# A change to a kernel

A Trainium2 kernel in raw Bass. Each change is traced through the code before it is run; then its result is given, and at the end why.

## The kernel

This version passes the check below.

~~~python
from contextlib import ExitStack
import numpy as np
import concourse.bass as bass
from concourse import mybir
P = 128
QUAD = 32
TILES_PER_PAIR = 2
CHUNK = 4
GROUP = 4
GROUPS_PER_UNIT = 16
def dlrm_tower(nc, table, dense, ids, W1, b1, W2, b2, W3, out):
    fp32, int32 = mybir.dt.float32, mybir.dt.int32
    ALU, ACT = mybir.AluOpType, mybir.ActivationFunctionType
    B, F = ids.shape
    D = dense.shape[1]
    N1, N2 = W2.shape
    V = F + 1
    KT = -(-F // 4)
    last_rows = (F - 4 * (KT - 1)) * QUAD
    PAIRS = B // (P * TILES_PER_PAIR)
    NS = P * TILES_PER_PAIR
    UNITS = P // (GROUP * GROUPS_PER_UNIT)
    CHUNKS = -(-V // CHUNK)
    C1, C2 = N1 // P, N2 // P
    first_pair_row = D + F
    last_dense_row = first_pair_row + F * (F - 1) // 2
    DMA = 16
    evacs = [(CHUNKS + 1) // 2, CHUNKS // 2]
    with ExitStack() as ctx:
        def sb(name, shape, dt=fp32):
            return ctx.enter_context(nc.sbuf_tensor(name, shape, dt))
        def sem(name):
            return ctx.enter_context(nc.semaphore(name))
        ids_sb = sb("ids_sb", [P, TILES_PER_PAIR, F], int32)
        rows = sb("rows", [P, TILES_PER_PAIR, V, D])
        vecs_t = sb("vecs_t", [D, TILES_PER_PAIR, P, QUAD])
        dense_t = sb("dense_t", [D, NS])
        dots = sb("dots", [P, KT, NS])
        h1 = sb("h1", [P, C1, NS])
        h2 = sb("h2", [P, C2, NS])
        y = sb("y", [1, B])
        w_dots = sb("w_dots", [P, KT, N1])
        w_dense = sb("w_dense", [D, 2, N1])
        w2 = sb("w2", [P, C1, N2])
        w3 = sb("w3", [P, C2])
        bias1 = sb("bias1", [P, C1])
        bias2 = sb("bias2", [P, C2])
        ident = sb("ident", [P, P])
        chunk_ps = [ctx.enter_context(nc.psum_tensor(f"chunk_ps{b}", [P, CHUNK, P], fp32)) for b in range(2)]
        gram_ps = ctx.enter_context(nc.psum_tensor("gram_ps", [P, GROUPS_PER_UNIT, P], fp32))
        mlp_ps = [ctx.enter_context(nc.psum_tensor(f"mlp_ps{b}", [P, 2, NS], fp32)) for b in range(2)]
        ids_landed = [sem(f"ids_landed{h}") for h in range(TILES_PER_PAIR)]
        dense_landed = [sem(f"dense_landed{h}") for h in range(TILES_PER_PAIR)]
        rows_landed = [sem(f"rows_landed{h}") for h in range(TILES_PER_PAIR)]
        gathers_begun = sem("gathers_begun")
        weights_landed = sem("weights_landed")
        w_dots_zeroed = sem("w_dots_zeroed")
        w_dense_landed = sem("w_dense_landed")
        w_dense_summed = sem("w_dense_summed")
        ident_zeroed = sem("ident_zeroed")
        ident_ready = sem("ident_ready")
        pads_zeroed = sem("pads_zeroed")
        transposed = [sem(f"transposed{b}") for b in range(2)]
        chunk_moved = [sem(f"chunk_moved{b}") for b in range(2)]
        gram_ready = sem("gram_ready")
        dots_moved = [sem(f"dots_moved{e}") for e in range(2)]
        layer1_ready = [sem(f"layer1_ready{b}") for b in range(2)]
        h1_ready = [sem(f"h1_ready{b}") for b in range(2)]
        layer2_ready = [sem(f"layer2_ready{b}") for b in range(2)]
        h2_ready = [sem(f"h2_ready{b}") for b in range(2)]
        y_ps_ready = sem("y_ps_ready")
        y_moved = sem("y_moved")
        out_written = sem("out_written")
        ids_of = ids.rearrange("(i h p) f -> i h p f", h=TILES_PER_PAIR, p=P)
        dense_of = dense.rearrange("(i h p) d -> i h p d", h=TILES_PER_PAIR, p=P)
        def slot_used(i, h):
            return (i * TILES_PER_PAIR + h - TILES_PER_PAIR + 1) * evacs[0]
        def move_chunk(engine_copy, b, c, h):
            n = min(CHUNK, V - CHUNK * c)
            if c == CHUNKS - 1:
                engine_copy(dense_t[:, h * P:(h + 1) * P], chunk_ps[b][:, n - 1, :])
            return engine_copy(vecs_t[:, h, :, CHUNK * c:CHUNK * c + n].rearrange("d s v -> d v s"),
                               chunk_ps[b][:, 0:n, :])
        def move_dots(engine_copy, blocks, h, u):
            at = h * P + u * GROUP * GROUPS_PER_UNIT
            for s in blocks:
                for q in range(4):
                    n = len(range(q, F, 4))
                    last = engine_copy(
                        dots[q * QUAD:(q + 1) * QUAD, 0:n, at + s:at + GROUP * GROUPS_PER_UNIT:GROUP]
                        .rearrange("f k g -> f g k"),
                        gram_ps[s * QUAD:(s + 1) * QUAD, :, s * F + q:(s + 1) * F:4])
            return last
        block = ctx.enter_context(nc.Block())
        @block.sync
        def _(sp):
            for h in range(TILES_PER_PAIR):
                sp.dma_start(ids_sb[:, h, :], ids_of[0, h]).then_inc(ids_landed[h], DMA)
                sp.dma_start(rows[:, h, F, :], dense_of[0, h]).then_inc(dense_landed[h], DMA)
            with sp.Fori(1, PAIRS) as i:
                for h in range(TILES_PER_PAIR):
                    sp.wait_ge(rows_landed[h], i * (F * DMA))
                    sp.dma_start(ids_sb[:, h, :], ids_of[bass.ds(i, 1), h].rearrange("o p f -> (o p) f")).then_inc(ids_landed[h], DMA)
                    sp.wait_ge(transposed[0], slot_used(i, h))
                    sp.dma_start(rows[:, h, F, :], dense_of[bass.ds(i, 1), h].rearrange("o p d -> (o p) d")).then_inc(dense_landed[h], DMA)
            sp.wait_ge(y_moved, PAIRS)
            sp.dma_start(out.rearrange("b o -> o b"), y[:], allow_slow_non_contiguous=True).then_inc(out_written, DMA)
            sp.wait_ge(out_written, DMA)
        @block.gpsimd
        def _(pool):
            nc.gpsimd.memset(ident[:], 0.0).then_inc(ident_zeroed, 1)
            pool.wait_ge(ident_zeroed, 1)
            nc.gpsimd.affine_select(out=ident[:], in_=ident[:], compare_op=ALU.not_equal, fill=1.0,
                                    base=0, pattern=[[-1, P]], channel_multiplier=1).then_inc(ident_ready, 1)
            def gather(h):
                for f in range(F):
                    nc.gpsimd.indirect_dma_start(
                        out=rows[:, h, f, :], out_offset=None, in_=table[f],
                        in_offset=bass.IndirectOffsetOnAxis(ap=ids_sb[:, h, f:f + 1], axis=0),
                    ).then_inc(rows_landed[h], DMA)
            for h in range(TILES_PER_PAIR):
                pool.wait_ge(ids_landed[h], DMA)
                gather(h)
            with pool.Fori(1, PAIRS) as i:
                for h in range(TILES_PER_PAIR):
                    pool.wait_ge(ids_landed[h], (i + 1) * DMA)
                    pool.wait_ge(transposed[0], slot_used(i, h))
                    pool.sem_inc(gathers_begun, 1)
                    gather(h)
        @block.scalar
        def _(act):
            def copy(out_ap, in_ap):
                return nc.scalar.activation(out_ap, in_ap, ACT.Copy)
            act.dma_start(w_dense[:, 0, :], W1[0:D, :]).then_inc(w_dense_landed, DMA)
            act.dma_start(w_dense[:, 1, :], W1[last_dense_row:last_dense_row + D, :]).then_inc(w_dense_landed, DMA)
            act.dma_start(w2[:], W2.rearrange("(c p) n -> p c n", p=P)).then_inc(weights_landed, DMA)
            act.dma_start(w3[:], W3.rearrange("(c p) o -> p (c o)", p=P), allow_slow_non_contiguous=True).then_inc(weights_landed, DMA)
            act.dma_start(bias1[:], b1.rearrange("(c p) -> p c", p=P), allow_slow_non_contiguous=True).then_inc(weights_landed, DMA)
            act.dma_start(bias2[:], b2.rearrange("(c p) -> p c", p=P), allow_slow_non_contiguous=True).then_inc(weights_landed, DMA)
            act.wait_ge(w_dots_zeroed, 1)
            row = first_pair_row
            for g in range(F - 1):
                at, n = (g % 4) * QUAD, F - 1 - g
                act.dma_start(w_dots[at + g + 1:at + F, g // 4, :], W1[row:row + n, :]).then_inc(weights_landed, DMA)
                row += n
            for q in range(4):
                at, n = q * QUAD + F, len(range(q, F, 4))
                act.dma_start(w_dots[at:at + 1, 0:n, :],
                              W1[D + q:D + F:4, :].rearrange("(o k) n -> o k n", o=1)).then_inc(weights_landed, DMA)
            with act.Fori(0, PAIRS) as i:
                for h in range(TILES_PER_PAIR):
                    for c in range(1, CHUNKS, 2):
                        act.wait_ge(transposed[1], (i * TILES_PER_PAIR + h) * evacs[1] + c // 2 + 1)
                        move_chunk(copy, 1, c, h).then_inc(chunk_moved[1], 1)
                    for u in range(UNITS):
                        act.wait_ge(gram_ready, (i * TILES_PER_PAIR + h) * UNITS + u + 1)
                        move_dots(copy, (2, 3), h, u).then_inc(dots_moved[1], 1)
                act.wait_ge(layer1_ready[1], i + 1)
                for c in range(2, 4):
                    last = nc.scalar.activation(h1[:, c, :], mlp_ps[1][:, c - 2, :], ACT.Relu, bias=bias1[:, c:c + 1])
                last.then_inc(h1_ready[1], 1)
                act.wait_ge(layer2_ready[1], i + 1)
                nc.scalar.activation(h2[:, 1, :], mlp_ps[1][:, 0, :], ACT.Relu, bias=bias2[:, 1:2]).then_inc(h2_ready[1], 1)
        @block.vector
        def _(dve):
            nc.vector.memset(w_dots[:], 0.0).then_inc(w_dots_zeroed, 1)
            nc.vector.memset(vecs_t[:, :, :, V:QUAD], 0.0).then_inc(pads_zeroed, 1)
            dve.wait_ge(w_dense_landed, 2 * DMA)
            nc.vector.tensor_tensor(w_dense[:, 0, :], w_dense[:, 0, :], w_dense[:, 1, :], ALU.add).then_inc(w_dense_summed, 1)
            dve.wait_ge(weights_landed, (4 + F - 1 + 4) * DMA)
            with dve.Fori(0, PAIRS) as i:
                for h in range(TILES_PER_PAIR):
                    for c in range(0, CHUNKS, 2):
                        dve.wait_ge(transposed[0], (i * TILES_PER_PAIR + h) * evacs[0] + c // 2 + 1)
                        move_chunk(nc.vector.tensor_copy, 0, c, h).then_inc(chunk_moved[0], 1)
                    for u in range(UNITS):
                        dve.wait_ge(gram_ready, (i * TILES_PER_PAIR + h) * UNITS + u + 1)
                        move_dots(nc.vector.tensor_copy, (0, 1), h, u).then_inc(dots_moved[0], 1)
                dve.wait_ge(layer1_ready[0], i + 1)
                for c in range(2):
                    last = nc.vector.tensor_scalar(h1[:, c, :], mlp_ps[0][:, c, :], bias1[:, c:c + 1], 0.0, ALU.add, ALU.max)
                last.then_inc(h1_ready[0], 1)
                dve.wait_ge(layer2_ready[0], i + 1)
                nc.vector.tensor_scalar(h2[:, 0, :], mlp_ps[0][:, 0, :], bias2[:, 0:1], 0.0, ALU.add, ALU.max).then_inc(h2_ready[0], 1)
                dve.wait_ge(y_ps_ready, i + 1)
                nc.vector.tensor_scalar(y[:, bass.ds(i * NS, NS)], mlp_ps[0][0:1, 1, :], 1.0, None, ALU.mult).then_inc(y_moved, 1)
        @block.tensor
        def _(pe):
            pe.wait_ge(ident_ready, 1)
            pe.wait_ge(pads_zeroed, 1)
            pe.wait_ge(w_dense_summed, 1)
            pe.wait_ge(weights_landed, (4 + F - 1 + 4) * DMA)
            with pe.Fori(0, PAIRS) as i:
                for h in range(TILES_PER_PAIR):
                    tile = i * TILES_PER_PAIR + h
                    pe.wait_ge(rows_landed[h], (i + 1) * (F * DMA))
                    pe.wait_ge(dense_landed[h], (i + 1) * DMA)
                    for c in range(CHUNKS):
                        b = c % 2
                        if c >= 2:
                            pe.wait_ge(chunk_moved[b], tile * evacs[b] + c // 2)
                        for v in range(CHUNK * c, min(V, CHUNK * (c + 1))):
                            last = nc.tensor.transpose(chunk_ps[b][:, v - CHUNK * c, :], rows[:, h, v, :], ident[:])
                        last.then_inc(transposed[b], 1)
                    for b in range(2):
                        pe.wait_ge(chunk_moved[b], tile * evacs[b] + evacs[b])
                    for u in range(UNITS):
                        if (h, u) != (0, 0):
                            for e in range(2):
                                pe.wait_ge(dots_moved[e], tile * UNITS + u)
                        for n in range(GROUPS_PER_UNIT):
                            at = (u * GROUPS_PER_UNIT + n) * GROUP
                            last = nc.tensor.matmul(
                                gram_ps[:, n, 0:GROUP * F].rearrange("p (s g) -> p s g", s=GROUP),
                                vecs_t[:, h, at:at + GROUP, :].rearrange("d s v -> d (s v)"),
                                vecs_t[:, h, at:at + GROUP, 0:F], start=True, stop=True)
                        last.then_inc(gram_ready, 1)
                for e in range(2):
                    pe.wait_ge(dots_moved[e], (i + 1) * (TILES_PER_PAIR * UNITS))
                for c in range(C1):
                    to, cols = mlp_ps[c // 2][:, c % 2, :], slice(c * P, (c + 1) * P)
                    nc.tensor.matmul(to, w_dense[:, 0, cols], dense_t[:], start=True, stop=False)
                    for k in range(KT):
                        n = last_rows if k == KT - 1 else P
                        last = nc.tensor.matmul(to, w_dots[0:n, k, cols], dots[0:n, k, :], start=False, stop=(k == KT - 1))
                    if c % 2:
                        last.then_inc(layer1_ready[c // 2], 1)
                for b in range(2):
                    pe.wait_ge(h1_ready[b], i + 1)
                for m in range(C2):
                    for c in range(C1):
                        last = nc.tensor.matmul(mlp_ps[m][:, 0, :], w2[:, c, m * P:(m + 1) * P], h1[:, c, :],
                                                start=(c == 0), stop=(c == C1 - 1))
                    last.then_inc(layer2_ready[m], 1)
                for b in range(2):
                    pe.wait_ge(h2_ready[b], i + 1)
                for m in range(C2):
                    last = nc.tensor.matmul(mlp_ps[0][0:1, 1, :], w3[:, m:m + 1], h2[:, m, :],
                                            start=(m == 0), stop=(m == C2 - 1))
                last.then_inc(y_ps_ready, 1)
def kernel(**inputs):
    import concourse.bacc as bacc
    from concourse.bass_utils import run_bass_kernel_spmd
    nc = bacc.Bacc("TRN2", target_bir_lowering=False, num_devices=1)
    arrays, aps = {}, {}
    for name, a in inputs.items():
        a = np.ascontiguousarray(a)
        arrays[f"in_{name}"] = a
        aps[name] = nc.dram_tensor(f"in_{name}", a.shape, mybir.dt.from_np(a.dtype), kind="ExternalInput").ap()
    B, F = inputs["ids"].shape
    out = nc.dram_tensor("out_y", (B, 1), mybir.dt.float32, kind="ExternalOutput").ap()
    dlrm_tower(nc, [aps[f"tbl_{f}"] for f in range(F)], aps["r_dense_features"], aps["ids"],
               aps["W_top1"], aps["b_top1"], aps["W_top2"], aps["b_top2"], aps["W_top3"], out)
    return run_bass_kernel_spmd(nc, [arrays], core_ids=[0]).results[0]["out_y"]
~~~

## The check

Each version is built for the chip and then run in the instruction-level simulator with its race detector on. The run must end, and the outputs must be finite and agree with the reference within bounds. A version can fail by a data race, a semaphore race, a deadlock, NaN or inf, wrong values, a read of memory that it has not written, or a refusal by the build. The simulator fills memory that was never written with NaN and refuses most reads of bytes that still belong to an earlier tile.

## Change 1, to the kernel above

~~~diff
--- before.py
+++ after.py
@@ -4,12 +4,31 @@
 from concourse import mybir
 P = 128
 QUAD = 32
-TILES_PER_PAIR = 2
+TILES = 2
 CHUNK = 4
 GROUP = 4
 GROUPS_PER_UNIT = 16
-def dlrm_tower(nc, table, dense, ids, W1, b1, W2, b2, W3, out):
-    fp32, int32 = mybir.dt.float32, mybir.dt.int32
+ROWS_AT_MOST = 1024
+SLOTS = 4
+ON_CHIP = (9, 14, 15, 16, 24, 25)
+CHUNK_VECTORS = [[0, 1, 2, 3], [4, 5, 6, 7], [10, 11, 12, 13], [17, 18, 19, 20], [21, 22, 23], [8, 26]]
+DOT_BLOCKS = {0: (0,), 1: (1, 2, 3)}
+STEPS = [("transpose 0", 0), ("transpose 0", 1), ("layer 1", 0), ("look up", 0), ("transpose 0", 2), ("look up", 1),
+         ("layer 1", 1), ("look up", 2), ("transpose 0", 3), ("look up", 3), ("transpose 0", 4), ("layer 1", 2),
+         ("look up", 4), ("transpose 0", 5), ("look up", 5), ("gram", 0)] \
+    + [("transpose 1", n) for n in range(6)] \
+    + [("gram", 1), ("layer 1", 3), ("gram", 2), ("layer 2", 0), ("gram", 3), ("layer 3", 0)]
+DMA = 16
+def runs_of(vectors):
+    runs = []
+    for n, v in enumerate(vectors):
+        if runs and v == runs[-1][0] + runs[-1][1]:
+            runs[-1][1] += 1
+        else:
+            runs.append([v, 1, n])
+    return runs
+def dlrm_tower(nc, table, dense, ids, ids_t, W1, b1, W2, b2, W3, out):
+    fp32, fp32r, int32 = mybir.dt.float32, mybir.dt.float32r, mybir.dt.int32
     ALU, ACT = mybir.AluOpType, mybir.ActivationFunctionType
     B, F = ids.shape
     D = dense.shape[1]
@@ -17,25 +36,43 @@
     V = F + 1
     KT = -(-F // 4)
     last_rows = (F - 4 * (KT - 1)) * QUAD
-    PAIRS = B // (P * TILES_PER_PAIR)
-    NS = P * TILES_PER_PAIR
+    NS = P * TILES
+    PAIRS = B // NS
     UNITS = P // (GROUP * GROUPS_PER_UNIT)
-    CHUNKS = -(-V // CHUNK)
     C1, C2 = N1 // P, N2 // P
     first_pair_row = D + F
     last_dense_row = first_pair_row + F * (F - 1) // 2
-    DMA = 16
-    evacs = [(CHUNKS + 1) // 2, CHUNKS // 2]
+    WEIGHT_DMAS = 4 + (F - 1) + 4
+    gathered = [f for f in range(F) if f not in ON_CHIP]
+    sources = gathered + [F]
+    G, X = len(gathered), len(ON_CHIP)
+    TR = table[ON_CHIP[0]].shape[0]
+    M = ROWS_AT_MOST // P
+    TP = TR // M
+    assert all(table[f].shape[0] == TR for f in ON_CHIP) and TP * M == TR
+    CHUNKS = len(CHUNK_VECTORS)
+    assert sorted(sum(CHUNK_VECTORS, [])) == sources
+    fills = [step for step in STEPS if step[0] in ("look up", "transpose 0", "transpose 1")]
+    PER_BANK = len(fills) // 2
+    assert len(fills) == X + 2 * CHUNKS == 2 * PER_BANK
+    def fill_no(kind, n):
+        at = fills.index((kind, n))
+        return at % 2, at // 2
     with ExitStack() as ctx:
         def sb(name, shape, dt=fp32):
             return ctx.enter_context(nc.sbuf_tensor(name, shape, dt))
         def sem(name):
             return ctx.enter_context(nc.semaphore(name))
-        ids_sb = sb("ids_sb", [P, TILES_PER_PAIR, F], int32)
-        rows = sb("rows", [P, TILES_PER_PAIR, V, D])
-        vecs_t = sb("vecs_t", [D, TILES_PER_PAIR, P, QUAD])
-        dense_t = sb("dense_t", [D, NS])
-        dots = sb("dots", [P, KT, NS])
+        ids_sb = sb("ids_sb", [P, SLOTS, F], int32)
+        rows = sb("rows", [P, SLOTS, len(sources), D])
+        ids_wide = sb("ids_wide", [TP, X, NS], int32)
+        row_id = sb("row_id", [TP, M], int32)
+        onehot = sb("onehot", [TP, 2, M, NS], fp32r)
+        table_hi = sb("table_hi", [TP, X, M, D], fp32r)
+        table_lo = sb("table_lo", [TP, X, M, D], fp32r)
+        vecs = sb("vecs", [D, NS, QUAD])
+        dense_t = sb("dense_t", [D, 2, NS])
+        dots = sb("dots", [P, 2, KT, NS])
         h1 = sb("h1", [P, C1, NS])
         h2 = sb("h2", [P, C2, NS])
         y = sb("y", [1, B])
@@ -46,63 +83,114 @@
         bias1 = sb("bias1", [P, C1])
         bias2 = sb("bias2", [P, C2])
         ident = sb("ident", [P, P])
-        chunk_ps = [ctx.enter_context(nc.psum_tensor(f"chunk_ps{b}", [P, CHUNK, P], fp32)) for b in range(2)]
+        staging = [dots[0:TP, 1, 0:M * D // NS, :], h1[0:TP, 0:M * D // NS, :]]
+        fill_ps = [ctx.enter_context(nc.psum_tensor(f"fill_ps{b}", [P, CHUNK, P], fp32)) for b in range(2)]
         gram_ps = ctx.enter_context(nc.psum_tensor("gram_ps", [P, GROUPS_PER_UNIT, P], fp32))
         mlp_ps = [ctx.enter_context(nc.psum_tensor(f"mlp_ps{b}", [P, 2, NS], fp32)) for b in range(2)]
-        ids_landed = [sem(f"ids_landed{h}") for h in range(TILES_PER_PAIR)]
-        dense_landed = [sem(f"dense_landed{h}") for h in range(TILES_PER_PAIR)]
-        rows_landed = [sem(f"rows_landed{h}") for h in range(TILES_PER_PAIR)]
+        looked_up = [fill_ps[b][:].rearrange("d v s -> d (v s)")[:, 0:NS] for b in range(2)]
+        ids_landed = [sem(f"ids_landed{s}") for s in range(SLOTS)]
+        dense_landed = [sem(f"dense_landed{s}") for s in range(SLOTS)]
+        rows_landed = [sem(f"rows_landed{s}") for s in range(SLOTS)]
         gathers_begun = sem("gathers_begun")
+        ids_wide_landed = sem("ids_wide_landed")
+        table_landed = [sem(f"table_landed{s}") for s in range(2)]
+        table_hi_ready = sem("table_hi_ready")
+        table_lo_ready = sem("table_lo_ready")
         weights_landed = sem("weights_landed")
         w_dots_zeroed = sem("w_dots_zeroed")
         w_dense_landed = sem("w_dense_landed")
         w_dense_summed = sem("w_dense_summed")
         ident_zeroed = sem("ident_zeroed")
         ident_ready = sem("ident_ready")
+        row_id_ready = sem("row_id_ready")
         pads_zeroed = sem("pads_zeroed")
-        transposed = [sem(f"transposed{b}") for b in range(2)]
-        chunk_moved = [sem(f"chunk_moved{b}") for b in range(2)]
+        onehot_ready = sem("onehot_ready")
+        filled = [sem(f"filled{b}") for b in range(2)]
+        moved = [sem(f"moved{b}") for b in range(2)]
         gram_ready = sem("gram_ready")
         dots_moved = [sem(f"dots_moved{e}") for e in range(2)]
-        layer1_ready = [sem(f"layer1_ready{b}") for b in range(2)]
-        h1_ready = [sem(f"h1_ready{b}") for b in range(2)]
-        layer2_ready = [sem(f"layer2_ready{b}") for b in range(2)]
-        h2_ready = [sem(f"h2_ready{b}") for b in range(2)]
+        layer1_ready = sem("layer1_ready")
+        h1_ready = sem("h1_ready")
+        layer2_ready = sem("layer2_ready")
+        h2_ready = sem("h2_ready")
         y_ps_ready = sem("y_ps_ready")
         y_moved = sem("y_moved")
         out_written = sem("out_written")
-        ids_of = ids.rearrange("(i h p) f -> i h p f", h=TILES_PER_PAIR, p=P)
-        dense_of = dense.rearrange("(i h p) d -> i h p d", h=TILES_PER_PAIR, p=P)
-        def slot_used(i, h):
-            return (i * TILES_PER_PAIR + h - TILES_PER_PAIR + 1) * evacs[0]
-        def move_chunk(engine_copy, b, c, h):
-            n = min(CHUNK, V - CHUNK * c)
-            if c == CHUNKS - 1:
-                engine_copy(dense_t[:, h * P:(h + 1) * P], chunk_ps[b][:, n - 1, :])
-            return engine_copy(vecs_t[:, h, :, CHUNK * c:CHUNK * c + n].rearrange("d s v -> d v s"),
-                               chunk_ps[b][:, 0:n, :])
-        def move_dots(engine_copy, blocks, h, u):
+        ids_of = ids.rearrange("(q s p) f -> q s p f", s=SLOTS, p=P)
+        dense_of = dense.rearrange("(q s p) d -> q s p d", s=SLOTS, p=P)
+        def run_pairs(engine, pair):
+            pair(0, 0, False)
+            pair(0, 1, True)
+            with engine.Fori(1, PAIRS // 2) as q:
+                for p in range(2):
+                    pair(q, p, True)
+        def before(q, p):
+            return (q, 0) if p else (q - 1, 1)
+        def move_fill(copy, b, kind, n, p):
+            if kind == "look up":
+                return copy(vecs[:, :, ON_CHIP[n]], looked_up[b])
+            h = int(kind[-1])
+            for f, m, at in runs_of(CHUNK_VECTORS[n]):
+                last = copy(vecs[:, h * P:(h + 1) * P, f:f + m].rearrange("d s v -> d v s"), fill_ps[b][:, at:at + m, :])
+                if f + m == V:
+                    last = copy(dense_t[:, p, h * P:(h + 1) * P], fill_ps[b][:, at + m - 1, :])
+            return last
+        def move_dots(copy, blocks, p, h, u):
             at = h * P + u * GROUP * GROUPS_PER_UNIT
             for s in blocks:
-                for q in range(4):
-                    n = len(range(q, F, 4))
-                    last = engine_copy(
-                        dots[q * QUAD:(q + 1) * QUAD, 0:n, at + s:at + GROUP * GROUPS_PER_UNIT:GROUP]
+                for r in range(4):
+                    n = len(range(r, F, 4))
+                    last = copy(
+                        dots[r * QUAD:(r + 1) * QUAD, p, 0:n, at + s:at + GROUP * GROUPS_PER_UNIT:GROUP]
                         .rearrange("f k g -> f g k"),
-                        gram_ps[s * QUAD:(s + 1) * QUAD, :, s * F + q:(s + 1) * F:4])
+                        gram_ps[s * QUAD:(s + 1) * QUAD, :, s * F + r:(s + 1) * F:4])
             return last
         block = ctx.enter_context(nc.Block())
         @block.sync
         def _(sp):
-            for h in range(TILES_PER_PAIR):
-                sp.dma_start(ids_sb[:, h, :], ids_of[0, h]).then_inc(ids_landed[h], DMA)
-                sp.dma_start(rows[:, h, F, :], dense_of[0, h]).then_inc(dense_landed[h], DMA)
-            with sp.Fori(1, PAIRS) as i:
-                for h in range(TILES_PER_PAIR):
-                    sp.wait_ge(rows_landed[h], i * (F * DMA))
-                    sp.dma_start(ids_sb[:, h, :], ids_of[bass.ds(i, 1), h].rearrange("o p f -> (o p) f")).then_inc(ids_landed[h], DMA)
-                    sp.wait_ge(transposed[0], slot_used(i, h))
-                    sp.dma_start(rows[:, h, F, :], dense_of[bass.ds(i, 1), h].rearrange("o p d -> (o p) d")).then_inc(dense_landed[h], DMA)
+            sp.dma_start(ids_sb[:, 0, :], ids_of[0, 0]).then_inc(ids_landed[0], DMA)
+            sp.dma_start(ids_wide[:], ids_t[:, 0:NS].partition_broadcast(TP)).then_inc(ids_wide_landed, DMA)
+            for x, f in enumerate(ON_CHIP):
+                if x >= 2:
+                    sp.wait_ge(table_lo_ready, x - 1)
+                sp.dma_start(staging[x % 2].rearrange("p a b -> p (a b)"),
+                             table[f].rearrange("(p m) d -> p (m d)", m=M)).then_inc(table_landed[x % 2], DMA)
+                if x < SLOTS:
+                    if x:
+                        sp.dma_start(ids_sb[:, x, :], ids_of[0, x]).then_inc(ids_landed[x], DMA)
+                    sp.dma_start(rows[:, x, G, :], dense_of[0, x]).then_inc(dense_landed[x], DMA)
+            sp.dma_start(w_dense[:, 0, :], W1[0:D, :]).then_inc(w_dense_landed, DMA)
+            sp.dma_start(w_dense[:, 1, :], W1[last_dense_row:last_dense_row + D, :]).then_inc(w_dense_landed, DMA)
+            sp.dma_start(w2[:], W2.rearrange("(c p) n -> p c n", p=P)).then_inc(weights_landed, DMA)
+            sp.dma_start(w3[:], W3.rearrange("(c p) o -> p (c o)", p=P), allow_slow_non_contiguous=True).then_inc(weights_landed, DMA)
+            sp.dma_start(bias1[:], b1.rearrange("(c p) -> p c", p=P), allow_slow_non_contiguous=True).then_inc(weights_landed, DMA)
+            sp.dma_start(bias2[:], b2.rearrange("(c p) -> p c", p=P), allow_slow_non_contiguous=True).then_inc(weights_landed, DMA)
+            sp.wait_ge(w_dots_zeroed, 1)
+            row = first_pair_row
+            for g in range(F - 1):
+                at, n = (g % 4) * QUAD, F - 1 - g
+                sp.dma_start(w_dots[at + g + 1:at + F, g // 4, :], W1[row:row + n, :]).then_inc(weights_landed, DMA)
+                row += n
+            for r in range(4):
+                at, n = r * QUAD + F, len(range(r, F, 4))
+                sp.dma_start(w_dots[at:at + 1, 0:n, :],
+                             W1[D + r:D + F:4, :].rearrange("(o k) n -> o k n", o=1)).then_inc(weights_landed, DMA)
+            def load_ids_wide(q, p):
+                sp.wait_ge(onehot_ready, (2 * q + p) * X)
+                at = (2 * q + p) * NS
+                source = ids_t[:, at:at + NS] if isinstance(q, int) else ids_t[:, bass.ds(at, NS)]
+                sp.dma_start(ids_wide[:], source.partition_broadcast(TP)).then_inc(ids_wide_landed, DMA)
+            load_ids_wide(0, 1)
+            with sp.Fori(1, PAIRS // 2) as q:
+                for p in range(2):
+                    load_ids_wide(q, p)
+                    for h in range(TILES):
+                        s = 2 * p + h
+                        sp.wait_ge(rows_landed[s], q * (G * DMA))
+                        sp.dma_start(ids_sb[:, s, :], ids_of[bass.ds(q, 1), s].rearrange("o p f -> (o p) f")).then_inc(ids_landed[s], DMA)
+                        b, no = fill_no(f"transpose {h}", CHUNKS - 1)
+                        sp.wait_ge(filled[b], (2 * (q - 1) + p) * PER_BANK + (no + 1))
+                        sp.dma_start(rows[:, s, G, :], dense_of[bass.ds(q, 1), s].rearrange("o p d -> (o p) d")).then_inc(dense_landed[s], DMA)
             sp.wait_ge(y_moved, PAIRS)
             sp.dma_start(out.rearrange("b o -> o b"), y[:], allow_slow_non_contiguous=True).then_inc(out_written, DMA)
             sp.wait_ge(out_written, DMA)
@@ -112,136 +200,196 @@
             pool.wait_ge(ident_zeroed, 1)
             nc.gpsimd.affine_select(out=ident[:], in_=ident[:], compare_op=ALU.not_equal, fill=1.0,
                                     base=0, pattern=[[-1, P]], channel_multiplier=1).then_inc(ident_ready, 1)
-            def gather(h):
-                for f in range(F):
+            nc.gpsimd.iota(row_id[:], pattern=[[1, M]], base=0, channel_multiplier=M).then_inc(row_id_ready, 1)
+            def gather(s):
+                for n, f in enumerate(gathered):
                     nc.gpsimd.indirect_dma_start(
-                        out=rows[:, h, f, :], out_offset=None, in_=table[f],
-                        in_offset=bass.IndirectOffsetOnAxis(ap=ids_sb[:, h, f:f + 1], axis=0),
-                    ).then_inc(rows_landed[h], DMA)
-            for h in range(TILES_PER_PAIR):
-                pool.wait_ge(ids_landed[h], DMA)
-                gather(h)
-            with pool.Fori(1, PAIRS) as i:
-                for h in range(TILES_PER_PAIR):
-                    pool.wait_ge(ids_landed[h], (i + 1) * DMA)
-                    pool.wait_ge(transposed[0], slot_used(i, h))
+                        out=rows[:, s, n, :], out_offset=None, in_=table[f],
+                        in_offset=bass.IndirectOffsetOnAxis(ap=ids_sb[:, s, f:f + 1], axis=0),
+                    ).then_inc(rows_landed[s], DMA)
+            for s in range(SLOTS):
+                pool.wait_ge(ids_landed[s], DMA)
+                gather(s)
+            with pool.Fori(1, PAIRS // 2) as q:
+                for s in range(SLOTS):
+                    pool.wait_ge(ids_landed[s], (q + 1) * DMA)
+                    b, no = fill_no(f"transpose {s % 2}", CHUNKS - 1)
+                    pool.wait_ge(filled[b], (2 * (q - 1) + s // 2) * PER_BANK + (no + 1))
                     pool.sem_inc(gathers_begun, 1)
-                    gather(h)
+                    gather(s)
         @block.scalar
         def _(act):
             def copy(out_ap, in_ap):
                 return nc.scalar.activation(out_ap, in_ap, ACT.Copy)
-            act.dma_start(w_dense[:, 0, :], W1[0:D, :]).then_inc(w_dense_landed, DMA)
-            act.dma_start(w_dense[:, 1, :], W1[last_dense_row:last_dense_row + D, :]).then_inc(w_dense_landed, DMA)
-            act.dma_start(w2[:], W2.rearrange("(c p) n -> p c n", p=P)).then_inc(weights_landed, DMA)
-            act.dma_start(w3[:], W3.rearrange("(c p) o -> p (c o)", p=P), allow_slow_non_contiguous=True).then_inc(weights_landed, DMA)
-            act.dma_start(bias1[:], b1.rearrange("(c p) -> p c", p=P), allow_slow_non_contiguous=True).then_inc(weights_landed, DMA)
-            act.dma_start(bias2[:], b2.rearrange("(c p) -> p c", p=P), allow_slow_non_contiguous=True).then_inc(weights_landed, DMA)
-            act.wait_ge(w_dots_zeroed, 1)
-            row = first_pair_row
-            for g in range(F - 1):
-                at, n = (g % 4) * QUAD, F - 1 - g
-                act.dma_start(w_dots[at + g + 1:at + F, g // 4, :], W1[row:row + n, :]).then_inc(weights_landed, DMA)
-                row += n
-            for q in range(4):
-                at, n = q * QUAD + F, len(range(q, F, 4))
-                act.dma_start(w_dots[at:at + 1, 0:n, :],
-                              W1[D + q:D + F:4, :].rearrange("(o k) n -> o k n", o=1)).then_inc(weights_landed, DMA)
-            with act.Fori(0, PAIRS) as i:
-                for h in range(TILES_PER_PAIR):
-                    for c in range(1, CHUNKS, 2):
-                        act.wait_ge(transposed[1], (i * TILES_PER_PAIR + h) * evacs[1] + c // 2 + 1)
-                        move_chunk(copy, 1, c, h).then_inc(chunk_moved[1], 1)
-                    for u in range(UNITS):
-                        act.wait_ge(gram_ready, (i * TILES_PER_PAIR + h) * UNITS + u + 1)
-                        move_dots(copy, (2, 3), h, u).then_inc(dots_moved[1], 1)
-                act.wait_ge(layer1_ready[1], i + 1)
-                for c in range(2, 4):
-                    last = nc.scalar.activation(h1[:, c, :], mlp_ps[1][:, c - 2, :], ACT.Relu, bias=bias1[:, c:c + 1])
-                last.then_inc(h1_ready[1], 1)
-                act.wait_ge(layer2_ready[1], i + 1)
-                nc.scalar.activation(h2[:, 1, :], mlp_ps[1][:, 0, :], ACT.Relu, bias=bias2[:, 1:2]).then_inc(h2_ready[1], 1)
+            def relu1(q, p, b):
+                act.wait_ge(layer1_ready, (2 * q + p) * 2 + (b + 1))
+                for c in (2 * b, 2 * b + 1):
+                    last = nc.scalar.activation(h1[:, c, :], mlp_ps[b][:, c % 2, :], ACT.Relu, bias=bias1[:, c:c + 1])
+                last.then_inc(h1_ready, 1)
+            def relu2(q, p):
+                act.wait_ge(layer2_ready, 2 * q + (p + 1))
+                for m in range(C2):
+                    last = nc.scalar.activation(h2[:, m, :], mlp_ps[m][:, 0, :], ACT.Relu, bias=bias2[:, m:m + 1])
+                last.then_inc(h2_ready, 1)
+            def pair(q, p, mlp):
+                for kind, n in STEPS:
+                    if (kind, n) in fills and fill_no(kind, n)[0] == 1:
+                        act.wait_ge(filled[1], (2 * q + p) * PER_BANK + (fill_no(kind, n)[1] + 1))
+                        move_fill(copy, 1, kind, n, p).then_inc(moved[1], 1)
+                    elif kind == "gram":
+                        act.wait_ge(gram_ready, (2 * q + p) * (TILES * UNITS) + (n + 1))
+                        move_dots(copy, DOT_BLOCKS[1], p, n // UNITS, n % UNITS).then_inc(dots_moved[1], 1)
+                    elif kind == "layer 1" and n % 2 and mlp:
+                        relu1(*before(q, p), n // 2)
+                    elif kind == "layer 2" and mlp:
+                        relu2(*before(q, p))
+            for x in range(X):
+                act.wait_ge(table_landed[x % 2], (x // 2 + 1) * DMA)
+                copy(table_hi[:, x].rearrange("p m d -> p (m d)"),
+                     staging[x % 2].rearrange("p a b -> p (a b)")).then_inc(table_hi_ready, 1)
+            act.wait_ge(weights_landed, WEIGHT_DMAS * DMA)
+            run_pairs(act, pair)
+            for b in range(2):
+                relu1(PAIRS // 2 - 1, 1, b)
+            relu2(PAIRS // 2 - 1, 1)
         @block.vector
         def _(dve):
+            def build_onehot(q, p, x):
+                if x >= 2:
+                    b, no = fill_no("look up", x - 2)
+                    dve.wait_ge(filled[b], (2 * q + p) * PER_BANK + (no + 1))
+                nc.vector.tensor_tensor(
+                    onehot[:, x % 2], ids_wide[:, x, :].unsqueeze(1).to_broadcast([TP, M, NS]),
+                    row_id[:].unsqueeze(2).to_broadcast([TP, M, NS]), ALU.is_equal).then_inc(onehot_ready, 1)
+            def move_y(q, p):
+                dve.wait_ge(y_ps_ready, 2 * q + (p + 1))
+                at = (2 * q + p) * NS
+                to = y[:, at:at + NS] if isinstance(q, int) else y[:, bass.ds(at, NS)]
+                nc.vector.tensor_scalar(to, mlp_ps[0][0:1, 1, :], 1.0, None, ALU.mult).then_inc(y_moved, 1)
+            def pair(q, p, mlp):
+                dve.wait_ge(ids_wide_landed, (2 * q + (p + 1)) * DMA)
+                for x in range(2):
+                    build_onehot(q, p, x)
+                for kind, n in STEPS:
+                    if (kind, n) in fills and fill_no(kind, n)[0] == 0:
+                        dve.wait_ge(filled[0], (2 * q + p) * PER_BANK + (fill_no(kind, n)[1] + 1))
+                        move_fill(nc.vector.tensor_copy, 0, kind, n, p).then_inc(moved[0], 1)
+                    elif kind == "gram":
+                        dve.wait_ge(gram_ready, (2 * q + p) * (TILES * UNITS) + (n + 1))
+                        move_dots(nc.vector.tensor_copy, DOT_BLOCKS[0], p, n // UNITS, n % UNITS).then_inc(dots_moved[0], 1)
+                    elif kind == "layer 3" and mlp:
+                        move_y(*before(q, p))
+                    if kind == "look up" and n + 2 < X:
+                        build_onehot(q, p, n + 2)
             nc.vector.memset(w_dots[:], 0.0).then_inc(w_dots_zeroed, 1)
-            nc.vector.memset(vecs_t[:, :, :, V:QUAD], 0.0).then_inc(pads_zeroed, 1)
+            nc.vector.memset(vecs[:, :, V:QUAD], 0.0).then_inc(pads_zeroed, 1)
+            for x in range(X):
+                dve.wait_ge(table_hi_ready, x + 1)
+                nc.vector.tensor_tensor(table_lo[:, x].rearrange("p m d -> p (m d)"),
+                                        staging[x % 2].rearrange("p a b -> p (a b)"),
+                                        table_hi[:, x].rearrange("p m d -> p (m d)").bitcast(fp32),
+                                        ALU.subtract).then_inc(table_lo_ready, 1)
             dve.wait_ge(w_dense_landed, 2 * DMA)
             nc.vector.tensor_tensor(w_dense[:, 0, :], w_dense[:, 0, :], w_dense[:, 1, :], ALU.add).then_inc(w_dense_summed, 1)
-            dve.wait_ge(weights_landed, (4 + F - 1 + 4) * DMA)
-            with dve.Fori(0, PAIRS) as i:
-                for h in range(TILES_PER_PAIR):
-                    for c in range(0, CHUNKS, 2):
-                        dve.wait_ge(transposed[0], (i * TILES_PER_PAIR + h) * evacs[0] + c // 2 + 1)
-                        move_chunk(nc.vector.tensor_copy, 0, c, h).then_inc(chunk_moved[0], 1)
-                    for u in range(UNITS):
-                        dve.wait_ge(gram_ready, (i * TILES_PER_PAIR + h) * UNITS + u + 1)
-                        move_dots(nc.vector.tensor_copy, (0, 1), h, u).then_inc(dots_moved[0], 1)
-                dve.wait_ge(layer1_ready[0], i + 1)
-                for c in range(2):
-                    last = nc.vector.tensor_scalar(h1[:, c, :], mlp_ps[0][:, c, :], bias1[:, c:c + 1], 0.0, ALU.add, ALU.max)
-                last.then_inc(h1_ready[0], 1)
-                dve.wait_ge(layer2_ready[0], i + 1)
-                nc.vector.tensor_scalar(h2[:, 0, :], mlp_ps[0][:, 0, :], bias2[:, 0:1], 0.0, ALU.add, ALU.max).then_inc(h2_ready[0], 1)
-                dve.wait_ge(y_ps_ready, i + 1)
-                nc.vector.tensor_scalar(y[:, bass.ds(i * NS, NS)], mlp_ps[0][0:1, 1, :], 1.0, None, ALU.mult).then_inc(y_moved, 1)
+            dve.wait_ge(row_id_ready, 1)
+            run_pairs(dve, pair)
+            move_y(PAIRS // 2 - 1, 1)
         @block.tensor
         def _(pe):
-            pe.wait_ge(ident_ready, 1)
-            pe.wait_ge(pads_zeroed, 1)
-            pe.wait_ge(w_dense_summed, 1)
-            pe.wait_ge(weights_landed, (4 + F - 1 + 4) * DMA)
-            with pe.Fori(0, PAIRS) as i:
-                for h in range(TILES_PER_PAIR):
-                    tile = i * TILES_PER_PAIR + h
-                    pe.wait_ge(rows_landed[h], (i + 1) * (F * DMA))
-                    pe.wait_ge(dense_landed[h], (i + 1) * DMA)
-                    for c in range(CHUNKS):
-                        b = c % 2
-                        if c >= 2:
-                            pe.wait_ge(chunk_moved[b], tile * evacs[b] + c // 2)
-                        for v in range(CHUNK * c, min(V, CHUNK * (c + 1))):
-                            last = nc.tensor.transpose(chunk_ps[b][:, v - CHUNK * c, :], rows[:, h, v, :], ident[:])
-                        last.then_inc(transposed[b], 1)
+            def wait_bank(q, p, b, no):
+                if not (isinstance(q, int) and p == 0 and no == 0):
+                    pe.wait_ge(moved[b], (2 * q + p) * PER_BANK + no)
+            def look_up(q, p, x):
+                b, no = fill_no("look up", x)
+                if isinstance(q, int) and p == 0:
+                    pe.wait_ge(table_lo_ready, x + 1)
+                pe.wait_ge(onehot_ready, (2 * q + p) * X + (x + 1))
+                wait_bank(q, p, b, no)
+                for m in range(M):
+                    for part in (table_hi, table_lo):
+                        last = nc.tensor.matmul(looked_up[b], part[:, x, m, :], onehot[:, x % 2, m, :],
+                                                start=(m == 0 and part is table_hi), stop=(m == M - 1 and part is table_lo))
+                last.then_inc(filled[b], 1)
+            def transpose(q, p, h, n):
+                b, no = fill_no(f"transpose {h}", n)
+                s = 2 * p + h
+                if n == 0:
+                    pe.wait_ge(rows_landed[s], (q + 1) * (G * DMA))
+                    pe.wait_ge(dense_landed[s], (q + 1) * DMA)
+                wait_bank(q, p, b, no)
+                for at, v in enumerate(CHUNK_VECTORS[n]):
+                    last = nc.tensor.transpose(fill_ps[b][:, at, :], rows[:, s, sources.index(v), :], ident[:])
+                last.then_inc(filled[b], 1)
+            def gram(q, p, n):
+                h, u = n // UNITS, n % UNITS
+                if u == 0:
                     for b in range(2):
-                        pe.wait_ge(chunk_moved[b], tile * evacs[b] + evacs[b])
-                    for u in range(UNITS):
-                        if (h, u) != (0, 0):
-                            for e in range(2):
-                                pe.wait_ge(dots_moved[e], tile * UNITS + u)
-                        for n in range(GROUPS_PER_UNIT):
-                            at = (u * GROUPS_PER_UNIT + n) * GROUP
-                            last = nc.tensor.matmul(
-                                gram_ps[:, n, 0:GROUP * F].rearrange("p (s g) -> p s g", s=GROUP),
-                                vecs_t[:, h, at:at + GROUP, :].rearrange("d s v -> d (s v)"),
-                                vecs_t[:, h, at:at + GROUP, 0:F], start=True, stop=True)
-                        last.then_inc(gram_ready, 1)
-                for e in range(2):
-                    pe.wait_ge(dots_moved[e], (i + 1) * (TILES_PER_PAIR * UNITS))
-                for c in range(C1):
-                    to, cols = mlp_ps[c // 2][:, c % 2, :], slice(c * P, (c + 1) * P)
-                    nc.tensor.matmul(to, w_dense[:, 0, cols], dense_t[:], start=True, stop=False)
-                    for k in range(KT):
-                        n = last_rows if k == KT - 1 else P
-                        last = nc.tensor.matmul(to, w_dots[0:n, k, cols], dots[0:n, k, :], start=False, stop=(k == KT - 1))
-                    if c % 2:
-                        last.then_inc(layer1_ready[c // 2], 1)
-                for b in range(2):
-                    pe.wait_ge(h1_ready[b], i + 1)
+                        no = max(fill_no(kind, m)[1] for kind, m in STEPS[:STEPS.index(("gram", n))]
+                                 if (kind, m) in fills and fill_no(kind, m)[0] == b)
+                        pe.wait_ge(moved[b], (2 * q + p) * PER_BANK + (no + 1))
+                if not (isinstance(q, int) and p == 0 and n == 0):
+                    for e in range(2):
+                        pe.wait_ge(dots_moved[e], (2 * q + p) * (TILES * UNITS) + n)
+                for g in range(GROUPS_PER_UNIT):
+                    at = h * P + (u * GROUPS_PER_UNIT + g) * GROUP
+                    last = nc.tensor.matmul(gram_ps[:, g, 0:GROUP * F].rearrange("p (s g) -> p s g", s=GROUP),
+                                            vecs[:, at:at + GROUP, :].rearrange("d s v -> d (s v)"),
+                                            vecs[:, at:at + GROUP, 0:F], start=True, stop=True)
+                last.then_inc(gram_ready, 1)
+            def layer1(q, p, c):
+                if c == 0:
+                    for e in range(2):
+                        pe.wait_ge(dots_moved[e], (2 * q + (p + 1)) * (TILES * UNITS))
+                to, cols = mlp_ps[c // 2][:, c % 2, :], slice(c * P, (c + 1) * P)
+                nc.tensor.matmul(to, w_dense[:, 0, cols], dense_t[:, p, :], start=True, stop=False)
+                for k in range(KT):
+                    n = last_rows if k == KT - 1 else P
+                    last = nc.tensor.matmul(to, w_dots[0:n, k, cols], dots[0:n, p, k, :], start=False, stop=(k == KT - 1))
+                if c % 2:
+                    last.then_inc(layer1_ready, 1)
+            def layer2(q, p):
+                pe.wait_ge(h1_ready, (2 * q + p) * 2 + 2)
                 for m in range(C2):
                     for c in range(C1):
                         last = nc.tensor.matmul(mlp_ps[m][:, 0, :], w2[:, c, m * P:(m + 1) * P], h1[:, c, :],
                                                 start=(c == 0), stop=(c == C1 - 1))
-                    last.then_inc(layer2_ready[m], 1)
-                for b in range(2):
-                    pe.wait_ge(h2_ready[b], i + 1)
+                last.then_inc(layer2_ready, 1)
+            def layer3(q, p):
+                pe.wait_ge(h2_ready, 2 * q + (p + 1))
                 for m in range(C2):
                     last = nc.tensor.matmul(mlp_ps[0][0:1, 1, :], w3[:, m:m + 1], h2[:, m, :],
                                             start=(m == 0), stop=(m == C2 - 1))
                 last.then_inc(y_ps_ready, 1)
+            def pair(q, p, mlp):
+                if mlp and isinstance(q, int):
+                    pe.wait_ge(w_dense_summed, 1)
+                    pe.wait_ge(weights_landed, WEIGHT_DMAS * DMA)
+                for kind, n in STEPS:
+                    if kind == "look up":
+                        look_up(q, p, n)
+                    elif kind in ("transpose 0", "transpose 1"):
+                        transpose(q, p, int(kind[-1]), n)
+                    elif kind == "gram":
+                        gram(q, p, n)
+                    elif mlp:
+                        if kind == "layer 1":
+                            layer1(*before(q, p), n)
+                        elif kind == "layer 2":
+                            layer2(*before(q, p))
+                        elif kind == "layer 3":
+                            layer3(*before(q, p))
+            pe.wait_ge(ident_ready, 1)
+            pe.wait_ge(pads_zeroed, 1)
+            run_pairs(pe, pair)
+            for c in range(C1):
+                layer1(PAIRS // 2 - 1, 1, c)
+            layer2(PAIRS // 2 - 1, 1)
+            layer3(PAIRS // 2 - 1, 1)
 def kernel(**inputs):
     import concourse.bacc as bacc
     from concourse.bass_utils import run_bass_kernel_spmd
     nc = bacc.Bacc("TRN2", target_bir_lowering=False, num_devices=1)
+    inputs["ids_t"] = np.asarray(inputs["ids"]).T[list(ON_CHIP)]
     arrays, aps = {}, {}
     for name, a in inputs.items():
         a = np.ascontiguousarray(a)
@@ -249,6 +397,6 @@
         aps[name] = nc.dram_tensor(f"in_{name}", a.shape, mybir.dt.from_np(a.dtype), kind="ExternalInput").ap()
     B, F = inputs["ids"].shape
     out = nc.dram_tensor("out_y", (B, 1), mybir.dt.float32, kind="ExternalOutput").ap()
-    dlrm_tower(nc, [aps[f"tbl_{f}"] for f in range(F)], aps["r_dense_features"], aps["ids"],
+    dlrm_tower(nc, [aps[f"tbl_{f}"] for f in range(F)], aps["r_dense_features"], aps["ids"], aps["ids_t"],
                aps["W_top1"], aps["b_top1"], aps["W_top2"], aps["b_top2"], aps["W_top3"], out)
     return run_bass_kernel_spmd(nc, [arrays], core_ids=[0]).results[0]["out_y"]
~~~

### Trace

1. The diff in order.
 - Constants: `TILES`, `SLOTS = 4`, `ON_CHIP` (6 features), `CHUNK_VECTORS`, `DOT_BLOCKS`, `STEPS`.
 - Setup: asserts, `fills`, `PER_BANK`.
 - SBUF: `ids_sb` and `rows` take 4 slots; `ids_wide`, `row_id`, `onehot`, `table_hi` and `table_lo` are new; `vecs` is one pair wide; `dense_t` and `dots` double; `staging` views `dots[:,1]` and `h1`.
 - PSUM: `fill_ps` replaces `chunk_ps`; `mlp_ps` and `gram_ps` are kept.
 - Semaphores: `filled`, `moved`, `onehot_ready`, the table ones; the layer ones become single.
 - Queues: SP takes the weights; Pool gathers 20 features; ACT does all relus; DVE does one-hots and y; PE runs layers 1 to 3 one pair late.
 - Host: `ids_t`.

2. Fill numbering. Walking `STEPS` gives T0.0 (bank 0, no 0), T0.1 (1,0), L0 (0,1), T0.2 (1,1), L1 (0,2), L2 (1,2), T0.3 (0,3), L3 (1,3), T0.4 (0,4), L4 (1,4), T0.5 (0,5), L5 (1,5), and T1.0 to T1.5 as (0,6), (1,6), (0,7), (1,7), (0,8), (1,8). That is 18 fills and `PER_BANK` = 9. `CHUNK_VECTORS` holds 21 vectors = 20 gathered + dense, so the assert holds.

3. Space. With D=128, N1=512, N2=256, M=8, the per-partition bytes are: ids_sb 416, rows 43008, ids_wide 6144, row_id 32, onehot 16384, table halves 49152, vecs 32768, dense_t 2048, dots 14336, h1 4096, h2 2048, w_dots 14336, w_dense 4096, w2 4096, w3 and biases 32, ident 512. The sum is 193504. The Trainium skill's SBUF page leaves about 208 KiB, so `y` has about 19 KiB. B is not printed; B=4096 fits with about 3 KiB left. PSUM: 2 + 4 + 2 banks = 8, exactly full.

4. Staging and table halves. SP waits `table_lo_ready, x - 1` before refilling `staging[x % 2]`: x=2 needs 1, which follows both ACT's hi copy and DVE's lo subtract. `table_landed[x%2]` has one DMA in flight. Are `dots[:,1]` and `h1` written while staging lives? Their first compute writes come in pair 1, after `gram_ready` and `layer1_ready` from PE, which has waited `table_lo_ready` 6 in pair 0. Closed.

5. One-hot. `row_id[p,m] = 8p+m` matches `"(p m) d -> p (m d)"`. `build_onehot` x≥2 waits for lookup x-2. For x = 0, 1 of the next pair there is no own wait; DVE has already met `gram_ready` for gram 0, issued after L5 on PE, and MATMULs complete in program order. `ids_wide` is refilled after `onehot_ready >= (2q+p)*6`: 6 for pair 1, 12 for pair 2. The operands of the matmul are both fp32r and each is written under that type; the bitcast is only for the subtract. hi + lo keeps precision.

6. Rows and ids. Does SP or Pool overwrite a live slot? T0.5 and T1.5 are the last transposes of a slot, and both engines wait `filled[b]` for `(2(q-1)+p)*9 + no+1`: q=1, p=0, h=0 gives 6; h=1 gives 9. Dense sits in chunk 5, so this covers it. ids wait on `rows_landed[s] >= q*320`. Nothing else increments these in that window. Closed.

7. `vecs`. Next-pair moves wait on `filled`, incremented by a transpose issued after gram 3 on PE. gram 0 waits 6 in each bank, gram 2 waits 9. Pads are zeroed. `dense_t` and `dots` alternate on p, and a rewrite two pairs later follows PE's `layer 1` reads. Closed.

8. Deadlock. PE's L(n) needs `onehot` n, which DVE builds after L(n-2) fills; `moved` waits follow the same `STEPS` order. SP's `load_ids_wide(q,0)` needs pair (q-1,1)'s one-hots, whose slots 2 and 3 were loaded one trip earlier. ACT's `layer1_ready` thresholds are 1 then 2 for the first pair; `h1_ready` 2. No cycle appears.

9. gram evacuation. DVE reads block 0, ACT blocks 1 to 3: different quadrants of one bank, which the PSUM page of the Trainium skill allows. PE waits both `dots_moved` before rewriting `gram_ps`.

10. `mlp_ps[0]`. Readers: relu1 and relu2 on ACT, `move_y` on DVE (`mlp_ps[0][0:1, 1, :]`). relu2 is covered by `layer3`'s `h2_ready`. What orders `move_y` before PE's next write of the bank? `y_moved` is awaited only by SP, at the end. In the old code `layer 1` waited on the same iteration's `dots_moved`, which DVE raised after the previous `move_y`. In the new one, `layer1` c=0 waits `(2*q + (p + 1)) * 4` for the earlier pair.

11. Run for a middle step, pairs (0,1) to (1,0). DVE ends pair (0,1): `move_dots` gram 3 (dots_moved[0] = 8), then `move_y(0,0)`. PE: gram 3, `layer3(0,0)`, then T0.0 (moved[0] ≥ 18, raised before `move_y`), T0.1 (an ACT move), then `layer1(0,1,0)`, waiting dots_moved ≥ 8, also met before `move_y`. It writes `mlp_ps[0][:, 0, :]` in the bank and quadrant that `move_y` may be reading. c=1 here comes after L0 and L1, whose new one-hots DVE builds after `move_y`, so its bytes are safe in the loop.

12. Run for the tail. After `run_pairs`, PE issues `layer1(PAIRS // 2 - 1, 1, c)` for c = 0, 1 with no lookup between. The only wait is `dots_moved >= PAIRS*4`, which DVE raises on gram 3 before the last in-loop `move_y`. c=1 targets `mlp_ps[0][:, 1, :]` with `start=True`: the very bytes (partition 0, 256 columns) that `move_y` of the previous pair reads. Could another chain close it? `weights_landed`, ACT's `dots_moved`, and the `h1_ready` and `h2_ready` already met come from ACT or earlier points; none follows `move_y`. The access pair is left unordered, with true byte overlap.

13. Weighing. Staging, one-hot, slot and deadlock questions close. What remains is DVE's `move_y` against PE's `layer1`: a same-bank conflict at each pair boundary, and at the tail an overwrite of the bytes being read. Timing may often favour DVE, so values could come out right, but the race detector looks for a missing order. The forecast is a data race on `mlp_ps[0]`.

Verdict before the run: it fails with a data race (chance of passing: 10 in 100).

### Result

The version failed with a data race.

~~~text
PsumBankConflict: PSUM bank conflict (core 0): PE WRITE(mlp_ps0) and the earlier DVE READ(mlp_ps0) both use PSUM bank 6, partitions 0-31, and nothing orders them: the earlier instruction is DVE instruction #76 and engine PE is only synchronized with DVE instructions through #75.
Prior Instruction I-1292 : DVE TensorScalarPtr wait:S[y_ps_ready]>=1 out=[dt.float32@y_set:[[2048, 1], [1, 256]]] in=[dt.float32@mlp_ps0_set+256:[[512, 1], [1, 256]], 1] op0=AluOpType.mult reverse0=False op1=AluOpType.bypass reverse1=False apply_transpose=False is_tensor_scalar_addr=False is_scalar_tensor_tensor=False is_tensor_tensor_scan=False negate_second_output=False  update:S[y_moved]++1
Current Instruction I-2073 :  PE Matmult wait:S[dots_moved1]>=R[PE_tmp_2069] out=[dt.float32@mlp_ps0_set:[[512, 128], [1, 256]]] in=[dt.float32@dense_t_set+256:[[512, 128], [1, 256]], dt.float32@w_dense_set:[[1024, 128], [1, 128]]] start_tensor_calc=True stop_tensor_calc=False tile_size=(128, 128) tile_position=(0, 0) 
~~~

## Trying a fix

Step 11 found this. DVE instruction #76 is `move_y(0, 0)` (`y_ps_ready` >= 1); the PE write of bank 6 is `layer1` c=0 for pair (0,1), with `dense_t_set+256`. Its `dots_moved` waits reach only #75. A `y_moved` wait supplies the missing order, including at step 12's tail.

~~~diff
--- before.py
+++ after.py
@@ -341,4 +341,6 @@
                     for e in range(2):
                         pe.wait_ge(dots_moved[e], (2 * q + (p + 1)) * (TILES * UNITS))
+                    if not (isinstance(q, int) and p == 0):
+                        pe.wait_ge(y_moved, 2 * q + p)
                 to, cols = mlp_ps[c // 2][:, c % 2, :], slice(c * P, (c + 1) * P)
                 nc.tensor.matmul(to, w_dense[:, 0, cols], dense_t[:, p, :], start=True, stop=False)
~~~

Pair j's `layer1` now waits for `y_moved` >= j, thus for `move_y` of pair j - 1; pair 0 needs no wait. DVE reaches that move from `layer3` and gram 3, both already issued on PE, so no cycle arises. The in-loop and tail calls share the line. `relu1` and `relu2` remain covered by `h1_ready` and `h2_ready`. A hidden later race or the split-table arithmetic remains the risk, judged small. Chance of passing: 87 in 100.

The patched version passed the check.

The run confirms that `y_moved` closes the reported pair; the patched version was not run on a chip. The patch cures the fault in the loop. The tail calls take the same wait. It adds no more order than the shared bank requires. It gives up the overlap of `layer1` c=0 with the earlier pair's `move_y`.

## Why change 1 failed

The Trainium skill's PSUM page gives the rule: two engines must be ordered per bank × quadrant, not per byte. Before the change, `layer 1` waited for `dots_moved` of its own iteration, which DVE raised after the earlier iteration's y move, so these lines were ordered.

A run on a chip can go wrong: the page reports PSUM_COLLISION (status 1004) and wrong read data for such a pair. No overlap was measured.

The trace in hindsight. The forecast was right, and by the right cause. Step 13's "at each pair boundary" is false: `pair(0, 0, False)` issues no y move, so the first such boundary is (0,1) to (1,0). Step 8's "loaded one trip earlier" fails for q=1, whose slots 2 and 3 were loaded before the loop. Step 3's total of 193504 recounts correctly; of its dimensions the message bears out D = 128 (the 128 partitions of `dense_t_set`) and N1 = 512 (half of the `w_dense_set` row of 1024). The message's `y_set` row of 2048 gives B, so `y` takes 8192 bytes and fits. Step 12's tail fault was not run; the patched version covers it with the wait inside `layer1`.

To carry over. When a stage is delayed by one iteration, recheck each PSUM bank's reader against its next writer on the same bank and quadrant: a semaphore that the reader's engine raises before the read no longer orders it, and the tail outside the loop needs its own check.
